# A change to a kernel

A Trainium2 kernel in raw Bass. Each change is traced through the code before it is run; then its result is given, and at the end why.

## The inputs

From the reference program:

~~~python
kernel_name = 'mk_cond_seq_d1_seqx_r2_fb3a59'
~~~

The reference program's inputs, by name, type and shape:

~~~text
x: float32 [4, 1024, 512]
cond_1024: float32 [4, 512]
mask_BxS_bk1: bool [4, 1024]
L0_cond_qkv_w: float32 [1536, 512]
L0_cond_qkv_b: float32 [1536]
L0_cond_proj_w: float32 [512, 512]
L0_cond_proj_b: float32 [512]
L0_cond_fc1_w: float32 [2048, 512]
L0_cond_fc1_b: float32 [2048]
L0_cond_fc2_w: float32 [512, 2048]
L0_cond_fc2_b: float32 [512]
L0_cond_ada_w: float32 [3072, 512]
L0_cond_ada_b: float32 [3072]
~~~

## The kernel

This version passes the check below. Parts that the changes do not touch are left out, as marked.

~~~python
from contextlib import ExitStack
import concourse.bass as bass
from concourse import mybir
F32 = mybir.dt.float32
F32R = mybir.dt.float32r
U8 = mybir.dt.uint8
ALU = mybir.AluOpType
ACT = mybir.ActivationFunctionType
AX_X = mybir.AxisListType.X
B, S, C = 4, 1024, 512
HEADS, HD, HIDDEN = 16, 32, 2048
EPS = 1e-6
P = 128
KT = C // P
TT = S // P
G = C // P
HG = HEADS // G
JT = HIDDEN // G // P
N = 512
HALVES = S // N
TILES = HG * TT
STACK = 3 * HD
MASK_ROW = STACK
# ... lines 24 to 37 left out
EARLY = HG - 1
# ... lines 39 to 43 left out
KEY_ORDER = [(0, 0), (0, 1), (0, 2), (1, 0), (1, 1), (0, 3), (1, 2), (1, 3)] + [(kt, h) for kt in range(2, TT) for h in range(HG)]
LAST_STORES = ((0, 4), (4, 6), (6, 7), (7, 8))
def known(index, value):
    return isinstance(index, int) and index == value
def fillers(n, with_mlp):
    if with_mlp:
        values = [("v", half, k) for half in range(HALVES) for k in range(KT)]
        paired = [("fc2", tt, term) for terms in ((0, 1), (2,)) for tt in range(2) for term in terms]
        slots = list(enumerate(values + paired + [("fc2", tt, term) for tt in range(2, TT - 2) for term in range(3)]))
        slots += [(27, ("fc2", TT - 2, 0)), (29, ("fc2", TT - 1, 0))]
        slots += [(TILES + 2 * i + term - 1, ("fc2", TT - 2 + i, term)) for i in range(2) for term in (1, 2)]
    elif n == G - 1:
        slots = [(4 * (c * KT + f), ("ada", 3 + c, f)) for c in range(2) for f in range(KT)]
        slots += [(t, ("v", half, k)) for half in range(HALVES) for k, t in enumerate(((5, 6, 7, 9), (17, 18, 19, 21))[half])]
        slots += [(t, ("proj", tt, 0)) for tt, t in enumerate((1, 3, 11, 13, 15, 23, 25, 27))]
    else:
        groups = [(what, half) for what in ("q", "k", "v") for half in range(HALVES)]
        pieces = []
        for index, (what, half) in enumerate(groups):
            pieces += [(what, half, k) for k in range(KT)]
# ... lines 64 to 70 stand in the diff
        at.setdefault(t, []).append((what, i, part))
        due[(what, i)] = t + 1
    return at, {t: [u for u in due if due[u] == t] for t in due.values()}
def tail_half(n, what, i):
    if n is None:
        return i % 2
    if n == G - 1:
        return 0 if what == "ada" else 1
    return (i + 1) % 2 if what == "proj" and i < 6 else i % 2
def held_earlier(n, what, i):
    order = []
    for units in (fillers(n, False)[0][t] for t in sorted(fillers(n, False)[0])):
        order += [(w, j) for w, j, part in units if part == 0]
    same = [u for u in order[:order.index((what, i))] if tail_half(n, *u) == tail_half(n, what, i)]
# ... lines 85 to 103 left out
def weighed_after(j):
# ... lines 105 to 107 left out
    return (0, 0) if j == HG * 2 - 1 else None
def keys_through(kt):
    return 1 + max(j for j, (k, h) in enumerate(KEY_ORDER) if k == kt)
def block_kernel(nc, x, cond_t, mask, wqkv, wproj, wfc1, wfc2, proj_b, fc2_b, ada_wt, ada_bt, ada_bg, out):
    x1_dram = nc.dram_tensor("x1_dram", (B, S, C), F32, kind="Internal").ap()
    gate_dram = nc.dram_tensor("gate_dram", (B, 2 * C), F32, kind="Internal").ap()
    bias_dram = nc.dram_tensor("bias_dram", (B, C), F32, kind="Internal").ap()
    with ExitStack() as ctx:
        def sb(name, shape, dt=F32):
            return ctx.enter_context(nc.sbuf_tensor(name, shape, dt))
        def sem(name):
            return ctx.enter_context(nc.semaphore(name))
# ... lines 120 to 122 left out
        x_next = sb("x_next", [P, TT, C])
        mlp_acc = sb("mlp_acc", [P, TT, C])
        h1_hi = sb("h1_hi", [P, KT, S], F32R)
        h1_lo = sb("h1_lo", [P, KT, S], F32R)
        k_st = sb("k_st", [P, HG, S], F32R)
        v_tok = sb("v_tok", [P, TT, P])
        mask_u8 = sb("mask_u8", [P, S], U8)
        ident = sb("ident", [P, P])
        head_sel = sb("head_sel", [2 * HG, P], F32R)
# ... lines 132 to 136 left out
        head_ones = max_rows[0:2 * HG, :]
        mod_all = sb("mod_all", [P, B, NMOD])
        mod = sb("mod", [P, NMOD])
        eps_col = sb("eps_col", [P, 1])
        table_warm = sb("table_warm", [P, 1])
# ... lines 142 to 155 left out
        (h2_hi, h2_lo), (ada_w,), (alt_q, alt_k) = in_turn(
            [("h2_hi", [P, KT, S], F32R), ("h2_lo", [P, KT, S], F32R)],
            [("ada_w", [P, 4, KT, C], F32)],
            [("alt_q", [P, HG, S], F32R), ("alt_k", [P, HG, S], F32R)],
        )
        ctx.enter_context(nc.sbuf_tensor("h2_region", [P, 2 * KT * S], F32))
        big = in_turn(
            [(f"u_{part}{j}", [P, S], F32R)
             for part, j in (("lo", 1), ("lo", 2), ("lo", 3), ("hi", 1), ("lo", 0), ("hi", 2), ("hi", 3), ("hi", 0))],
            [("probs", [P, 2 * HG, S], F32)],
            [("qf", [P, S], F32), ("q_lo", [P, S], F32R), ("k_hi", [P, S], F32R), ("q_hi", [P, S], F32R),
             ("u_lo0_room", [P, S], F32), ("kf", [P, S], F32), ("k_lo", [P, S], F32R)],
        )
        (u_lo1, u_lo2, u_lo3, u_hi1, u_lo0, u_hi2, u_hi3, u_hi0), (probs,), (qf, q_lo, k_hi, q_hi, _, kf, k_lo) = big
        u_hi, u_lo = (u_hi0, u_hi1, u_hi2, u_hi3), (u_lo0, u_lo1, u_lo2, u_lo3)
        ctx.enter_context(nc.sbuf_tensor("big_region", [P, 2 * HG * S], F32))
        (w_hi,), (den_bc, den_row) = in_turn(
            [("w_hi", [P, FC1_W], F32R)],
            [("den_bc", [P, S], F32), ("den_row", [2 * HG, S], F32R)],
# ... lines 175 to 184 left out
        (q_st,), (w2_hi, w2_lo), (_, w2_in) = in_turn(
            [("q_st", [P, HG, S], F32R)],
# ... lines 187 to 189 left out
        ctx.enter_context(nc.sbuf_tensor("q_region", [P, HG * S], F32))
        v_ch = sb("v_ch", [P, S])
        (attn_ch,), (gate1, row2) = in_turn(
            [("attn_ch", [P, S], F32)],
            [("gate1", [P, C], F32), ("row2", [P, C], F32)],
        )
        ctx.enter_context(nc.sbuf_tensor("attn_region", [P, S], F32))
        pair = [ctx.enter_context(nc.psum_tensor(f"pair{i}", [P, S], F32)) for i in range(3)]
        tail = ctx.enter_context(nc.psum_tensor("tail", [P, S], F32))
        consts_ready = sem("consts_ready")
        ident_zero = sem("ident_zero")
        stacks_primed = sem("stacks_primed")
        alt_primed = sem("alt_primed")
        small_loaded = sem("small_loaded")
        ada_loaded = [sem(f"ada_loaded{i}") for i in range(6)]
        silu_step = sem("silu_step")
        silu_exp = sem("silu_exp")
        silu_ready = sem("silu_ready")
        ada_done = sem("ada_done")
# ... lines 209 to 214 stand in the diff
        mask_spread = sem("mask_spread")
        mod_ready = [sem("mod1_ready"), sem("mod2_ready")]
        acc_loaded = sem("acc_loaded")
        var_ready = [sem("var1_ready"), sem("var2_ready")]
        std_ready = [sem("std1_ready"), sem("std2_ready")]
        norm_ready = [sem("norm1_ready"), sem("norm2_ready")]
        norm_t = [sem("norm1_t"), sem("norm2_t")]
        even_out = [sem("even1_out"), sem("even2_out")]
        odd_out = [sem("odd1_out"), sem("odd2_out")]
        norm_step = sem("norm1_step")
# ... lines 225 to 245 left out
        qk_w_ready = sem("qk_w_ready")
# ... lines 247 to 250 left out
        k_full_ready = sem("k_full_ready")
        q_hi_ready = sem("q_hi_ready")
        k_hi_ready = sem("k_hi_ready")
# ... lines 254 to 256 left out
        v_ch_ready = sem("v_ch_ready")
        v_t = sem("v_t")
        v_ready = sem("v_ready")
        q_loaded = [sem(f"q_stack_loaded{h}") for h in range(HG)]
        k_loaded = [sem(f"k_stack_loaded{h}") for h in range(HG)]
# ... lines 262 to 266 left out
        stat_ready = sem("stat_ready")
# ... lines 268 to 292 left out
        def row_block(dram, b):
            return dram[bass.ds(b, 1)].rearrange("o (t p) c -> p (o t) c", p=P)
        ada_late = mlp_acc[:, :, :].rearrange("p (i k) c -> p i k c", i=2)
        def ada(i):
            return ada_late[:, i - 3] if i in (3, 4) else ada_w[:, {0: 0, 1: 1, 2: 2, 5: 3}[i]]
# ... lines 298 to 316 left out
        def place(units, what, i):
            return pair[units.index((what, i)) % 3]
# ... lines 319 to 328 left out
                step(b * G, 0, b * G - G, b, ln2=b - 1)
                with eng.Fori(1, G - 1) as g:
                    step(b * G + g, g, b * G + g - G, b)
                step(b * G + G - 1, G - 1, b * G - 1, b, ln1=ln1, fin=b - 1)
            for b in range(1, B - 1):
                batch(b, b + 1)
            batch(B - 1, None)
        @block.sync
        def _(sp):
            sp.dma_start(cond[:, :], cond_t).then_inc(small_loaded, 16)
# ... lines 339 to 349 stand in the diff
                sp.dma_start(st[part * HD:(part + 1) * HD, h, :].bitcast(F32),
                             src[h * HD:(h + 1) * HD, :].bitcast(F32)).then_inc(loaded[h], 16)
            def stack_q(n):
                sp.wait_ge(q_hi_ready, n + 1)
                for part in (0, 1):
                    for h in range(HG):
                        stack_rows(q_hi, stacks(n)[0], part, h, q_loaded)
# ... lines 357 to 365 stand in the diff
                        sp.wait_ge(k_lo_ready, n + 1)
                    stack_rows(k_lo, stacks(n)[1], 1, h, k_loaded)
            def load_fc2(m, g):
                for c in range(JT):
                    sp.wait_ge(fc1_full, JT * HALVES * m + JT + c + 1)
                    sp.dma_start(w_in[:, c * C:(c + 1) * C], at(wfc2, g)[:, c * C:(c + 1) * C]).then_inc(chunk_loaded[c], 16)
            def load_fc1(m, g):
                sp.wait_ge(fc2_full, TT * m)
                sp.dma_start(w_in[:, :], at(wfc1, g)).then_inc(raw_loaded, 16)
            def load_gate(b):
                sp.dma_start(gate1[:, :], gate_dram[bass.ds(b, 1), 0:C].broadcast_to((P, C))).then_inc(gate1_loaded, 16)
            def load_bias(b):
                sp.dma_start(row2[:, :], bias_dram[bass.ds(b, 1), :].broadcast_to((P, C))).then_inc(bias_loaded, 16)
# ... lines 379 to 381 left out
            def load_wqkv(n):
                sp.wait_ge(v_ch_ready, HALVES * n)
                sp.dma_start(qkv_in[:, :], at(wqkv, n % G)).then_inc(wqkv_loaded, 16)
            def late_rows_and_denominators(n):
                for late, heads in ((0, slice(0, EARLY)), (1, slice(EARLY, HG))):
                    sp.wait_ge(stat_t_ready, 3 * n + late + 1)
                    sp.dma_start(stacks(n)[0][MAX_ROW:MAX_ROW + 2, heads, :].bitcast(F32).rearrange("r h (t j) -> r (h t) j", j=P),
                                 max_rows[turns[late][2], :]).then_inc(rows_loaded[late], 16)
                sp.wait_ge(stat_t_ready, 3 * n + 3)
                sp.dma_start(den_row[:, :].bitcast(F32).rearrange("h (t j) -> h t j", j=P),
                             den_rows[0:2 * TILES, :]).then_inc(den_loaded, 16)
# ... lines 393 to 400 stand in the diff
                    sp.dma_start(x_next[:, :, :], row_block(x, 1)).then_inc(x_loaded, 16)
                    for i in (3, 4):
                        sp.dma_start(ada(i), ada_wt[i]).then_inc(ada_loaded[i], 16)
                    sp.dma_start(w_proj[:, :], at(wproj, 0)).then_inc(wproj_loaded, 16)
                    sp.wait_ge(ada_done, 4)
                    sp.wait_ge(mask_rows, 2)
                    sp.dma_start(alt_k[STACK:STACK + 3, :, :].bitcast(F32), k_st[STACK:STACK + 3, :, :].bitcast(F32)).then_inc(alt_primed, 16)
                    sp.dma_start(alt_q[MASK_ROW:MASK_ROW + 1, :, :].bitcast(F32), q_st[MASK_ROW:MASK_ROW + 1, :, :].bitcast(F32)).then_inc(alt_primed, 16)
                    sp.wait_ge(gates_ready, 3)
                    sp.dma_start(gate_dram, gate_rows[:, :]).then_inc(gates_stored, 16)
# ... lines 411 to 414 left out
                if n < G - 1:
                    stack_q(n + 1)
                    stack_k(n + 1)
                else:
                    sp.wait_ge(k_full_ready, HALVES * (n + 1))
                    sp.dma_start(mask_u8[:, :], mask[ln1:ln1 + 1].broadcast_to((P, S))).then_inc(mask_loaded, 16)
                late_rows_and_denominators(n)
                if n < G - 1:
                    load_wqkv(n + 2)
# ... lines 424 to 426 left out
                if n == G - 1:
                    load_fc1(0, 0)
                    sp.wait_ge(ada_done, 6)
                    sp.dma_start(mlp_acc[:, :, :], fc2_b.broadcast_to((P, TT, C))).then_inc(mlp_acc_loaded, 16)
            def step(n, g, m, b, ln1=None, ln2=None, fin=None):
# ... lines 432 to 434 left out
                last_batch = known(b, B - 1)
                stack_q(n)
                if ln2 is not None:
                    sp.wait_ge(proj_added, TT * G * b)
                    sp.dma_start(row_block(x1_dram, ln2), attn_acc[:, :, :]).then_inc(x1_stored, 16)
                stack_k(n)
                if ln1 is not None:
                    sp.dma_start(mask_u8[:, :], mask[bass.ds(ln1, 1)].broadcast_to((P, S))).then_inc(mask_loaded, 16)
                if not (last_batch and known(g, G - 1)):
                    sp.wait_ge(v_ch_ready, HALVES * (n + 1))
# ... lines 445 to 447 left out
                if ln2 is not None:
                    load_bias(b)
                    sp.wait_ge(mask_rows, 2 * (b + 1))
                    for st in (k_st, q_st):
                        sp.dma_start(st[MASK_ROW:MASK_ROW + 1, 1:HG, :].bitcast(F32),
                                     st[MASK_ROW:MASK_ROW + 1, 0:1, :].broadcast_to((1, HG - 1, S)).bitcast(F32)).then_inc(mask_spread, 16)
                load_fc2(m, g)
                if ln2 is not None:
                    sp.wait_ge(x1_stored, 16 * b)
                    sp.dma_start(attn_acc[:, :, :], row_block(x, b)).then_inc(acc_loaded, 16)
# ... lines 458 to 460 left out
                if fin is not None:
                    sp.dma_start(x_next[:, :, :], row_block(x1_dram, fin)).then_inc(x1_again, 16)
                    sp.dma_start(row2[:, :], gate_dram[bass.ds(fin, 1), C:2 * C].broadcast_to((P, C))).then_inc(x1_again, 16)
                late_rows_and_denominators(n)
                load_fc1(m + 1, g + 1 if not known(g, G - 1) else 0)
                if ln2 is not None and not last_batch:
                    sp.wait_ge(even_low[1], TT // 2 * b)
                    sp.wait_ge(odd_low[1], TT // 2 * b)
                    sp.dma_start(x_next[:, :, :], row_block(x, b + 1)).then_inc(x_loaded, 16)
                if fin is not None:
                    sp.wait_ge(final_ready, b)
                    sp.dma_start(row_block(out, fin), mlp_acc[:, :, :]).then_inc(out_stored, 16)
                    sp.wait_ge(out_stored, 16 * b)
                    sp.dma_start(mlp_acc[:, :, :], fc2_b.broadcast_to((P, TT, C))).then_inc(mlp_acc_loaded, 16)
# ... lines 475 to 480 left out
            sp.dma_start(spare_row, gate_dram[B - 1:B, C:2 * C].broadcast_to((P, C))).then_inc(x1_again, 16)
# ... lines 482 to 487 left out
            for first, end in LAST_STORES:
                sp.wait_ge(final_ready, B - 1 + end)
                sp.dma_start(row_block(out, B - 1)[:, first:end, :], mlp_acc[:, first:end, :]).then_inc(out_stored, 16)
# ... lines 491 to 502 left out
        def _(pool):
            nc.gpsimd.memset(ident[:, :], 0.0).then_inc(ident_zero, 1)
            nc.gpsimd.memset(head_ones[:, :], 0.0).then_inc(ident_zero, 1)
            nc.gpsimd.memset(eps_col[:, :], EPS).then_inc(ident_zero, 1)
# ... lines 507 to 510 left out
            nc.gpsimd.affine_select(out=sel, in_=sel, compare_op=ALU.not_equal, fill=1.0,
                                    base=0, pattern=[[-1, HG], [0, HD]], channel_multiplier=1).then_inc(ident_zero, 1)
            pool.wait_ge(ident_zero, 4)
            nc.gpsimd.affine_select(out=sel, in_=sel, compare_op=ALU.not_equal, fill=1.0,
                                    base=-HG, pattern=[[-1, HG], [0, HD]], channel_multiplier=1).then_inc(ident_zero, 1)
# ... lines 516 to 529 left out
            def norm_low(which, b, tiles):
                for t in tiles:
                    pool.wait_ge(even_split[which], TT // 2 * b + t // 2 + 1)
                    cols = slice(t * P, (t + 1) * P)
                    nc.gpsimd.tensor_tensor(lows[which][:, :, cols], x_next[:, t, :].rearrange("p (k c) -> p k c", c=P),
# ... lines 535 to 538 left out
            def qk_weights_low(n):
                pool.wait_ge(qk_w_hi_ready, n + 1)
                qkv_low(0)
                qkv_low(1).then_inc(qk_w_ready, 1)
            def v_weights_low(n):
                pool.wait_ge(v_w_hi_ready, n + 1)
                qkv_low(2).then_inc(v_w_ready, 1)
            def q_low(n):
                pool.wait_ge(q_hi_ready, n + 1)
                nc.gpsimd.tensor_tensor(q_lo[:, :], qf[:, :], q_hi[:, :].bitcast(F32), ALU.subtract).then_inc(q_lo_ready, 1)
            def k_low(n):
# ... lines 550 to 555 stand in the diff
                    done = nc.gpsimd.tensor_tensor(attn_acc[:, t, :], attn_acc[:, t, :], row2[:, :], ALU.add)
                done.then_inc(acc_ready, 1)
            def gate_projection(n, b):
                pool.wait_ge(wproj_loaded, 16 * (n + 1))
                pool.wait_ge(gate1_loaded, 16 * (n + 1))
                nc.gpsimd.tensor_tensor(w_proj[:, :], w_proj[:, :], gate1[:, :], ALU.mult).then_inc(wproj_gated, 1)
            def finish(b):
                pool.wait_ge(x1_again, 32 * b)
                pool.wait_ge(fc2_added, TT * G * b)
                for t in range(TT):
                    done = nc.gpsimd.tensor_tensor(mlp_acc[:, t, :], mlp_acc[:, t, :], row2[:, :], ALU.mult)
                done.then_inc(mlp_gated, 1)
                pool.wait_ge(mlp_gated, b)
                for t in range(TT):
                    done = nc.gpsimd.tensor_tensor(mlp_acc[:, t, :], mlp_acc[:, t, :], x_next[:, t, :], ALU.add)
                done.then_inc(final_ready, 1)
            def step(n, g, m, b, ln1=None, ln2=None, fin=None):
                more = not (known(b, B - 1) and known(g, G - 1))
                if m is not None or known(n, 0):
                    q_low(n)
                    if ln2 is not None:
                        norm_low(1, ln2, range(0, TT // 2, 2))
                    k_low(n)
                if known(n, 0):
                    qk_weights_low(1)
                    v_weights_low(1)
                if m is None and n < G - 1:
                    pool.wait_ge(q_full_ready, HALVES * (n + 2))
                    nc.gpsimd.tensor_copy(q_hi[:, :], qf[:, :]).then_inc(q_hi_ready, 1)
                    q_low(n + 1)
                    pool.wait_ge(k_full_ready, HALVES * (n + 2))
                    nc.gpsimd.tensor_copy(k_hi[:, :], kf[:, :]).then_inc(k_hi_ready, 1)
                    k_low(n + 1)
                if ln2 is not None:
                    norm_low(1, ln2, range(TT // 2, TT, 2))
                if ln1 is not None:
                    norm_low(0, ln1, range(0, TT // 2, 2))
                if m is not None and more:
                    v_weights_low(n + 1)
                if ln1 is not None:
# ... lines 596 to 598 left out
                if known(g, 0):
# ... lines 600 to 610 left out
                elif known(g, G - 1):
# ... lines 612 to 624 left out
        def norm_evacuate(eng_is_act, which, b, t):
            for k in range(KT):
                src, o = norm_place(which, t)
                src = src[:, o + k * P:o + (k + 1) * P]
                dst = x_next[:, t, k * P:(k + 1) * P] if eng_is_act else src
# ... lines 630 to 637 left out
        def _(act):
            act.wait_ge(small_loaded, 64)
            nc.scalar.activation(silu[:, :], cond[:, :], ACT.Exp, scale=-1.0).then_inc(silu_exp, 1)
            def standard_deviation(which, b, part=None):
                ts = token_tiles(part)
                act.wait_ge(var_ready[which], b + 1 if part is None else 2 * b + part + 1)
                nc.scalar.activation(std[:, ts], mean_var[:, ts, 1], ACT.Sqrt, bias=eps_col[:, 0:1]).then_inc(std_ready[which], 1)
            def v_out(n, half, place):
                act.wait_ge(v_full, HALVES * n + half + 1)
                nc.scalar.activation(v_ch[:, half * N:(half + 1) * N], tail_place(place), ACT.Identity,
                                     bias=qkv_in[:, QKV_W + 2:QKV_W + 3]).then_inc(v_ch_ready, 1)
            def normalize2(b, m):
                act.wait_ge(w_ready, 2 * JT * m + JT)
                nc.scalar.activation(table_warm[:, :], eps_col[:, 0:1], ACT.Sqrt)
                for part in range(2):
                    standard_deviation(1, b, part)
                    act.wait_ge(norm2_shift, 2 * b + part + 1)
                    for t in range(TT)[token_tiles(part)]:
                        nc.scalar.activation(x_next[:, t, :], attn_acc[:, t, :], ACT.Identity, bias=shift[:, t:t + 1],
# ... lines 657 to 659 left out
            def even_high(which, b, tiles):
                for t in tiles:
                    evacuate(which, b, t)
                    act.wait_ge(even_out[which], TT // 2 * b + t // 2 + 1)
                    nc.scalar.activation(highs[which][:, :, t * P:(t + 1) * P],
                                         x_next[:, t, :].rearrange("p (k c) -> p k c", c=P), ACT.Copy).then_inc(even_split[which], 1)
            def gelus(m, alone=False, more=False, n=None, ln1=None, mask_b=None):
                for i in range(JT * HALVES):
                    j, half = i % JT, i // JT
                    act.wait_ge(fc1_full, JT * HALVES * m + i + 1)
                    if i == 1 and not alone:
                        for h in range(HG):
                            act.wait_ge(q_loaded[h], 16 * 3 * (n + 1))
                    if i == 2 and not alone:
                        act.wait_ge(k_lo_ready, n + 1)
                    if i == 3 and not alone:
                        for h in range(HG):
                            act.wait_ge(k_loaded[h], 16 * 3 * (n + 1))
# ... lines 678 to 684 left out
                    if more and i == V_SPLIT_AFTER:
                        v_weights_high(n + 1)
# ... lines 687 to 691 left out
            def v_weights_high(n):
                act.wait_ge(wqkv_loaded, 16 * (n + 1))
                nc.scalar.activation(qkv_hi[:, 2 * N:3 * N], qkv_in[:, 2 * N:3 * N], ACT.Copy).then_inc(v_w_hi_ready, 1)
# ... lines 695 to 699 left out
            def mask_rows_of_head(b, h):
                act.wait_ge(mask_loaded, 16 * (b + 1))
                row = mask_u8[MASK_ROW:MASK_ROW + 1, :]
                nc.scalar.activation(k_st[MASK_ROW:MASK_ROW + 1, h, :], row, ACT.Copy, scale=NEG, bias=-NEG)
                nc.scalar.activation(q_st[MASK_ROW:MASK_ROW + 1, h, :], row, ACT.Copy).then_inc(mask_rows, 2)
# ... lines 705 to 707 left out
                act.wait_ge(chunk_loaded[c], 16 * (m + 1))
                nc.scalar.activation(hi[:, cols], raw[:, cols], ACT.Copy).then_inc(w_hi_ready, 1)
            def evacuate(which, b, t):
                if t == 0:
                    act.wait_ge(mod_ready[which], 2 * b + 2 if which else b + 1)
                act.wait_ge(norm_t[which], TT * b + t + 1)
                norm_evacuate(True, which, b, t)
            def set_mask_rows(b):
                act.wait_ge(mask_loaded, 16 * (b + 1))
                act.wait_ge(stacks_primed, 1)
# ... lines 718 to 726 stand in the diff
                    q_high(0)
                    k_high(0)
                    for half in range(HALVES):
                        v_out(0, half, half)
                    return
                if n == 1:
                    standard_deviation(0, 1)
                act.wait_ge(v_t, n + 1)
                nc.scalar.activation(v_tok[:, :, :].rearrange("p t c -> p (t c)"), pair[V_PAIR][:, :], ACT.Copy).then_inc(v_ready, 1)
                if ln1 is not None:
# ... lines 737 to 743 left out
            def step(n, g, m, b, ln1=None, ln2=None, fin=None):
                if m is None:
                    lone_start(n, ln1)
                else:
# ... lines 748 to 757 left out
                    gelus(m, False, not (known(b, B - 1) and known(g, G - 1)), n, ln1, b if ln2 is not None else None)
                more = not (known(b, B - 1) and known(g, G - 1))
                due = fillers(n, m is not None)[1]
                units = query_units() + key_units()
                def moved_out(t):
                    for what, half in due.get(t, ()):
                        if what == "v" and more:
                            if known(n, 0) and half == 0:
                                act.wait_ge(gates_stored, 32)
                            v_out(n + 1, half, tail_half(None if m is not None else n, what, half))
# ... lines 768 to 778 left out
                if m is None and n < G - 1:
                    for h in range(HG):
                        act.wait_ge(q_loaded[h], 16 * 3 * (n + 2))
                        act.wait_ge(k_loaded[h], 16 * 3 * (n + 2))
                for j, (kt, h) in enumerate(KEY_ORDER):
# ... lines 784 to 788 left out
                    nc.scalar.activation(probs[:, (kt % 2) * HG + h, :], place(units, "key", j)[:, :], ACT.Exp).then_inc(exp_done, 1)
# ... lines 790 to 801 left out
        def _(dve):
# ... lines 803 to 822 left out
            def gate_row(row):
                nc.vector.tensor_tensor(gate_rows[:, row * C:(row + 1) * C], tail_place(row)[0:B, :],
                                        gate_bias[:, row * C:(row + 1) * C], ALU.add).then_inc(gates_ready, 1)
            def gated_bias_row():
                dve.wait_ge(gates_ready, 1)
                nc.vector.tensor_tensor(gate_bias[:, 0:C], gate_rows[:, 0:C], row2[0:B, :], ALU.mult).then_inc(gates_ready, 1)
            def pick_mod(which, b, part=None):
                if not known(b, 0):
                    dve.wait_ge(even_out[which], TT // 2 * b)
                vecs = slice(2 * KT * which, 2 * KT * (which + 1))
                if part is not None:
# ... lines 834 to 841 stand in the diff
                for t in range(TT):
                    last = nc.vector.bn_aggr(mean_var[:, t, :], bn6[:, t, :])
                last.then_inc(var_ready[0], 1)
            def normalize1(b):
                dve.wait_ge(std_ready[0], b + 1)
                nc.vector.reciprocal(rstd[:, :], std[:, :]).then_inc(norm_step, 1)
                dve.wait_ge(norm_step, 3 * b + 2)
                nc.vector.scalar_tensor_tensor(out=shift[:, :], in0=mean_var[:, :, 0], scalar=-1.0, in1=rstd[:, :],
                                               op0=ALU.mult, op1=ALU.mult).then_inc(norm_step, 1)
                dve.wait_ge(norm_step, 3 * b + 3)
                for t in range(TT):
                    nc.vector.tensor_scalar(x_next[:, t, :], x_next[:, t, :], rstd[:, t:t + 1], shift[:, t:t + 1],
                                            ALU.mult, ALU.add).then_inc(norm_ready[0], 1)
            def add_and_variance2(n, b, part):
# ... lines 856 to 858 left out
                for i, t in enumerate(ts):
# ... lines 860 to 899 left out
            def qk_weights_high(n):
                dve.wait_ge(wqkv_loaded, 16 * n + 16)
                nc.vector.tensor_scalar(qkv_in[:, 0:N], qkv_in[:, 0:N], SCALE, None, ALU.mult)
                nc.vector.tensor_scalar(qkv_in[:, QKV_W:QKV_W + 1], qkv_in[:, QKV_W:QKV_W + 1], SCALE, None, ALU.mult).then_inc(wq_scaled, 1)
                nc.vector.tensor_copy(qkv_hi[:, N:2 * N], qkv_in[:, N:2 * N])
                dve.wait_ge(wq_scaled, n + 1)
                nc.vector.tensor_copy(qkv_hi[:, 0:N], qkv_in[:, 0:N]).then_inc(qk_w_hi_ready, 1)
            def v_weights_high(n):
                nc.vector.tensor_copy(qkv_hi[:, 2 * N:3 * N], qkv_in[:, 2 * N:3 * N]).then_inc(v_w_hi_ready, 1)
            variance1(0)
            normalize1(0)
            qk_weights_high(0)
            v_weights_high(0)
            dve.wait_ge(ada_done, 2)
# ... lines 914 to 947 left out
            def mask_half(n, i, half, src):
                dst, ready = ((qf, q_full_ready), (kf, k_full_ready))[i]
                cols = slice(half * N, (half + 1) * N)
                dve.wait_ge(qkv_full, 2 * HALVES * n + HALVES * i + half + 1)
                nc.vector.scalar_tensor_tensor(out=dst[:, cols], in0=src,
                                               scalar=qkv_in[:, QKV_W + i:QKV_W + i + 1], in1=mask_u8[:, cols],
                                               op0=ALU.add, op1=ALU.mult).then_inc(ready, 1)
            def mask_q_or_k(n, i):
                for half in range(HALVES):
                    mask_half(n, i, half, pair[(Q_PAIR, K_PAIR)[i]][:, half * N:(half + 1) * N])
            def step(n, g, m, b, ln1=None, ln2=None, fin=None):
                if known(n, 0):
                    mask_q_or_k(n, 0)
# ... lines 961 to 973 stand in the diff
                    odd_high(0, ln1, (1, 3))
                    odd_high(0, ln1, (5, 7))
                if m is not None:
                    if ln2 is not None:
                        dve.wait_ge(mask_loaded, 16 * (b + 1))
                    mask_q_or_k(n, 0)
                    if ln2 is not None:
                        last_projection_and_norm2(n - 1, ln2)
                    if ln1 is not None:
                        pick_mod(0, ln1)
# ... lines 984 to 991 left out
                    if not known(g, 0):
# ... lines 993 to 1003 left out
                more = not (known(b, B - 1) and known(g, G - 1))
                due = fillers(n, m is not None)[1]
                units = query_units() + key_units()
                def max_split(i, first, end):
# ... lines 1008 to 1012 left out
                    nc.vector.tensor_tensor(max_cols[:, low], neg_max[:, first:end], max_cols[:, high], ALU.subtract).then_inc(stat_ready, 1)
                def turned_out(i):
                    _, rows, which = turns[i]
                    if i == 0:
                        dve.wait_ge(consts_ready, 2)
                        if not known(n, 0):
                            dve.wait_ge(den_loaded, 16 * n)
                    if i == 2:
                        dve.wait_ge(rows_loaded[0], 16 * (n + 1))
                        dve.wait_ge(rows_loaded[1], 16 * (n + 1))
                    dve.wait_ge(stat_turned, 3 * n + i + 1)
                    nc.vector.tensor_copy(rows[which, :], place(units, "turn", i)[which, 0:P]).then_inc(stat_t_ready, 1)
                def filled(t):
                    for what, i in due.get(t, ()):
                        if what == "fc2":
# ... lines 1028 to 1039 stand in the diff
                        u_last_low(m)
                    filled(t)
                    dve.wait_ge(score_full, TILES * n + t + 1)
                    nc.vector.tensor_reduce(neg_max[:, t:t + 1], place(units, "score", t)[:, :], AX_X, ALU.max,
                                            negate=True).then_inc(neg_max_ready, 1)
                    if t == EARLY_TILES - 1:
                        max_split(0, 0, EARLY_TILES)
                    if t == TURN0_AFTER + 1:
                        turned_out(0)
                max_split(1, EARLY_TILES, TILES)
                turned_out(1)
# ... lines 1051 to 1057 left out
                nc.vector.tensor_tensor(den_cols[:, TILES:2 * TILES], inv_den[:, :], den_cols[:, 0:TILES],
                                        ALU.subtract).then_inc(stat_ready, 1)
# ... lines 1060 to 1064 left out
                if m is None and n < G - 1:
                    qk_weights_high(n + 2)
                    v_weights_high(n + 2)
                elif m is not None and more:
                    qk_weights_high(n + 1)
                if known(n, 0) or ln2 is not None and not known(b, B - 1):
                    variance1(b + 1)
                if known(n, 1):
# ... lines 1073 to 1075 left out
                if known(g, 0):
# ... lines 1077 to 1102 left out
        def _(pe):
            pe.wait_ge(silu_ready, 1)
            sl = silu[:, :].rearrange("p (k b) -> p k b", b=B)
            def modulate_column(i, f):
                if f == 0:
                    pe.wait_ge(ada_loaded[i], 16)
                col = ((i if i < 2 else i - 1) * KT + f) * B
                for k in range(KT):
                    last = nc.tensor.matmul(tail[:, col:col + B], ada(i)[:, k, f * P:(f + 1) * P], sl[:, k, :],
                                            start=k == 0, stop=k == KT - 1)
                if f == KT - 1:
                    last.then_inc(ada_done, 1)
            def modulate_row(i, k, half):
                if k == 0:
                    pe.wait_ge(ada_loaded[i], 16)
                last = nc.tensor.matmul(tail_place(half)[0:B, :], sl[:, k, :], ada(i)[:, k, :], start=k == 0, stop=k == KT - 1)
                if k == KT - 1:
                    last.then_inc(ada_done, 1)
            def transpose_tile(which, b, t):
                src = x_next
# ... lines 1123 to 1130 left out
            def fc1(m, i, h2_lo_at=None):
# ... lines 1132 to 1137 left out
                for a, (w, h) in enumerate(((w_lo, h2_hi), (w_hi, h2_hi), (w_hi, h2_lo))):
# ... lines 1139 to 1157 left out
            def three_terms(dst, i, half, k):
                cols = slice((i * KT + k) * P, (i * KT + k + 1) * P)
                w_low = qkv_lo[:, cols]
                for a, (w, h) in enumerate(((w_low, h1_hi), (qkv_hi[:, cols], h1_hi), (qkv_hi[:, cols], h1_lo))):
# ... lines 1162 to 1174 left out
            def fc2_term(tt, term, u, w, half, alone=False):
# ... lines 1176 to 1180 left out
                elif term == 0 and tt == TT - 1 and not alone:
# ... lines 1182 to 1215 left out
            pe.wait_ge(qk_w_ready, 1)
            pe.wait_ge(even_low[0], TT // 4)
            pe.wait_ge(odd_low[0], TT // 4)
            def step(n, g, m, b, ln1=None, ln2=None, fin=None):
                if known(n, 0):
# ... lines 1221 to 1223 left out
                if m is not None or known(n, 0):
# ... lines 1225 to 1228 left out
                if m is not None or known(n, 0):
                    query_or_key(K_PAIR, 0)
                    if ln2 is None:
                        query_or_key(K_PAIR, 1)
                if known(n, 0):
                    for half in range(HALVES):
                        for k in range(KT):
                            v_piece(0, half, k, half)
                pe.wait_ge(v_ch_ready, HALVES * (n + 1))
                if ln2 is not None:
                    pe.wait_ge(proj_added, TT * n)
# ... lines 1240 to 1249 stand in the diff
                    for tt in range(TT):
                        if tt == 2:
                            pe.wait_ge(v_ready, n + 1)
                        if tt >= 4:
                            pe.wait_ge(proj_added, TT * n - TT + tt - 3)
                        project(n - 1, (tt,))
                if ln2 is not None:
                    pe.wait_ge(q_full_ready, HALVES * (n + 1))
                    for t in range(TT // 2):
                        transpose_tile(1, ln2, t)
# ... lines 1260 to 1282 left out
                elif ln1 is not None:
# ... lines 1284 to 1289 left out
                pe.wait_ge(mask_rows, 2 * (b + 1))
                if ln2 is not None:
                    pe.wait_ge(mask_spread, 32 * b)
                pe.wait_ge(q_full_ready, HALVES * (n + 1))
                pe.wait_ge(k_full_ready, HALVES * (n + 1))
                if m is not None:
                    pe.wait_ge(v_ready, n + 1)
                more = not (known(b, B - 1) and known(g, G - 1))
                at = fillers(n, m is not None)[0]
                if m is not None and not known(g, 0):
                    pe.wait_ge(proj_added, TT * n)
# ... lines 1301 to 1308 stand in the diff
                        if kt == 0:
                            if m is not None:
                                pe.wait_ge(fc2_added, TT * (m + 1))
                            elif n > 0:
                                pe.wait_ge(proj_added, TT * n)
                            pe.wait_ge(v_ch_ready, HALVES * (n + 2) if more else HALVES * (n + 1))
                        pe.wait_ge(exp_done, 2 * TILES * n + TILES + keys_through(kt))
                    for h in range(HG):
                        last = nc.tensor.matmul(tail[h * HD:(h + 1) * HD, half * N:(half + 1) * N],
                                                v_tok[:, kt, h * HD:(h + 1) * HD],
                                                probs[:, (kt % 2) * HG + h, half * N:(half + 1) * N],
                                                start=kt == 0, stop=kt == TT - 1)
                    last.then_inc(probs_used, 1)
                def free_half(what, i):
                    earlier, j = held_earlier(n, what, i) or (None, None)
# ... lines 1324 to 1330 stand in the diff
                        pe.wait_ge((q_full_ready, k_full_ready)[earlier == "k"], HALVES * (n + 1) + j + 1)
                    elif earlier == "v":
                        pe.wait_ge(v_ch_ready, HALVES * (n + 1) + j + 1)
                def fill(t):
                    for what, i, part in at.get(t, ()):
                        half = tail_half(None if m is not None else n, what, i)
                        if m is None and part == 0:
                            free_half(what, i)
                        if what == "fc2":
                            if i < 2 and part == 0 and more:
                                pe.wait_ge(v_ch_ready, HALVES * (n + 1) + i + 1)
                            fc2_piece(m, i, part)
                        elif what == "proj":
# ... lines 1344 to 1350 stand in the diff
                        elif more:
                            if m is not None and part == 0:
                                pe.wait_ge(u_ready, JT * HALVES * (m + 1) - 1 + i)
                            if ln1 is not None and part == 0:
                                pe.wait_ge(even_low[0], TT // 2 * ln1 + TT // 4 * (i + 1))
                                pe.wait_ge(odd_low[0], TT // 2 * ln1 + TT // 4 * (i + 1))
                            v_piece(n + 1, i, part, half)
                for p, (what, i) in enumerate(units):
                    if p >= 3:
                        before, prev = units[p - 3]
                        if before == "score":
                            pe.wait_ge(exp_done, 2 * TILES * n + prev + 1)
                        elif before == "key":
                            pe.wait_ge(exp_done, 2 * TILES * n + TILES + prev + 1)
                        elif before == "turn":
# ... lines 1366 to 1377 left out
                    if what == "score":
                        h, qt = i // TT, i % TT
                        if qt == 0:
                            pe.wait_ge(q_loaded[h], 16 * 3 * (n + 1))
                            pe.wait_ge(k_loaded[h], 16 * 3 * (n + 1))
# ... lines 1383 to 1387 left out
                    elif what == "turn":
                        pe.wait_ge(stat_ready, 3 * n + i + 1)
                        nc.tensor.transpose(dst[:, 0:P], turns[i][0][:, :], ident[:, :]).then_inc(stat_turned, 1)
                    elif what == "key":
# ... lines 1392 to 1409 left out
                if more and (m is not None or n == G - 1):
                    pe.wait_ge(qk_w_ready, n + 2)
# ... lines 1412 to 1438 left out
def kernel(x, cond_1024, mask_BxS_bk1, L0_cond_qkv_w, L0_cond_qkv_b, L0_cond_proj_w, L0_cond_proj_b,
# ... lines 1440 to 1452 left out
    ada = np.asarray(L0_cond_ada_w).reshape(6, C, KT, P).transpose(0, 3, 2, 1)
    ada_b = np.asarray(L0_cond_ada_b).reshape(6, KT, P)
    arrays = {
        "x": rows(x),
        "cond_t": rows(np.asarray(cond_1024).reshape(B, KT, P).transpose(2, 1, 0).reshape(P, KT * B)),
        "mask": rows(mask_BxS_bk1),
# ... lines 1459 to 1464 left out
        "ada_wt": rows(ada),
# ... lines 1466 to 1470 left out
    out = nc.dram_tensor("out_x", (B, S, C), F32, kind="ExternalOutput").ap()
# ... lines 1472 to 1474 left out
~~~

## The check

Each version is built for the chip and then run in the instruction-level simulator with its race detector on. The run must end, and the outputs must be finite and agree with the reference within bounds. A version can fail by a data race, a semaphore race, a deadlock, NaN or inf, wrong values, a read of memory that it has not written, or a refusal by the build. The simulator fills memory that was never written with NaN and refuses most reads of bytes that still belong to an earlier tile.

## Change 1, to the kernel above

~~~diff
--- before.py
+++ after.py
@@ -64,7 +64,10 @@
             if n:
                 pieces.insert(len(pieces) - 2, ("proj", index, 0))
         slots = list(enumerate(pieces))
-        if n:
+        if n == 0:
+            slots = [(HALVES * KT - 2 + t, piece) for t, piece in slots]
+            slots += [(half * KT + k, ("row", half, k)) for half in range(HALVES) for k in range(KT)]
+        else:
             slots += [(TILES + 2 * (tt - len(groups)), ("proj", tt, 0)) for tt in range(len(groups), TT)]
     at, due = {}, {}
     for t, (what, i, part) in sorted(slots):
@@ -209,6 +212,7 @@
         gates_ready = sem("gates_ready")
         mod_step = sem("mod_step")
         gates_stored = sem("gates_stored")
+        x_first = sem("x_first")
         x_loaded = sem("x_loaded")
         mask_loaded = sem("mask_loaded")
         mask_rows = sem("mask_rows")
@@ -339,11 +343,12 @@
             sp.dma_start(ada_bias[:, :], ada_bt).then_inc(small_loaded, 16)
             sp.dma_start(gate_bias[:, :], ada_bg.broadcast_to((B, 2 * C))).then_inc(small_loaded, 16)
             sp.dma_start(row2[0:B, :], proj_b[0].broadcast_to((B, C))).then_inc(small_loaded, 16)
-            sp.dma_start(x_next[:, :, :], row_block(x, 0)).then_inc(x_loaded, 16)
             sp.dma_start(ada(0), ada_wt[0]).then_inc(ada_loaded[0], 16)
+            sp.dma_start(mask_u8[:, :], mask[0:1].broadcast_to((P, S))).then_inc(mask_loaded, 16)
+            sp.dma_start(x_next[:, 0:TT // 2, :], row_block(x, 0)[:, 0:TT // 2, :]).then_inc(x_first, 16)
+            sp.dma_start(x_next[:, TT // 2:TT, :], row_block(x, 0)[:, TT // 2:TT, :]).then_inc(x_loaded, 16)
+            sp.dma_start(ada(1), ada_wt[1]).then_inc(ada_loaded[1], 16)
             sp.dma_start(qkv_in[:, :], at(wqkv, 0)).then_inc(wqkv_loaded, 16)
-            sp.dma_start(ada(1), ada_wt[1]).then_inc(ada_loaded[1], 16)
-            sp.dma_start(mask_u8[:, :], mask[0:1].broadcast_to((P, S))).then_inc(mask_loaded, 16)
             for i in (2, 5):
                 sp.dma_start(ada(i), ada_wt[i]).then_inc(ada_loaded[i], 16)
             def stack_rows(src, st, part, h, loaded):
@@ -357,9 +362,11 @@
                 sp.wait_ge(q_lo_ready, n + 1)
                 for h in range(HG):
                     stack_rows(q_lo, stacks(n)[0], 2, h, q_loaded)
-            def stack_k(n):
+            def stack_k(n, weights=None):
                 sp.wait_ge(k_hi_ready, n + 1)
                 for h in range(HG):
+                    if weights is not None and h == 2:
+                        load_wqkv(weights)
                     stack_rows(k_hi, stacks(n)[1], 0, h, k_loaded)
                     stack_rows(k_hi, stacks(n)[1], 2, h, k_loaded)
                     if h == 0:
@@ -393,8 +400,7 @@
             def lone_step(n, ln1):
                 if n == 0:
                     stack_q(0)
-                    stack_k(0)
-                    load_wqkv(1)
+                    stack_k(0, 1)
                     sp.dma_start(attn_acc[:, :, :], row_block(x, 0)).then_inc(acc_loaded, 16)
                     sp.wait_ge(even_low[0], TT // 2)
                     sp.wait_ge(odd_low[0], TT // 2)
@@ -550,6 +556,8 @@
                 pool.wait_ge(k_hi_ready, n + 1)
                 nc.gpsimd.tensor_tensor(k_lo[:, :], kf[:, :], k_hi[:, :].bitcast(F32), ALU.subtract).then_inc(k_lo_ready, 1)
             def start_sums(b):
+                if known(b, 0):
+                    pool.wait_ge(stat_ready, 3)
                 pool.wait_ge(acc_loaded, 16 * (b + 1))
                 pool.wait_ge(bias_loaded, 16 * (b + 1))
                 for t in range(TT):
@@ -718,9 +726,10 @@
                 row = mask_u8[MASK_ROW:MASK_ROW + 1, :].unsqueeze(1).broadcast_to((1, HG, S))
                 nc.scalar.activation(k_st[MASK_ROW:MASK_ROW + 1, :, :], row, ACT.Copy, scale=NEG, bias=-NEG).then_inc(mask_rows, 1)
                 nc.scalar.activation(q_st[MASK_ROW:MASK_ROW + 1, :, :], row, ACT.Copy).then_inc(mask_rows, 1)
+            set_mask_rows(0)
             act.wait_ge(consts_ready, 2)
+            nc.scalar.activation(table_warm[:, :], eps_col[:, 0:1], ACT.Sqrt)
             standard_deviation(0, 0)
-            set_mask_rows(0)
             even_high(0, 0, range(0, TT, 2))
             def lone_start(n, ln1):
                 if n == 0:
@@ -834,8 +843,13 @@
                     vecs = slice((2 * which + part) * KT, (2 * which + part + 1) * KT)
                 nc.vector.tensor_copy(mod[:, vecs], mod_all[:, bass.ds(b, 1), vecs].rearrange("p o f -> p (o f)")).then_inc(mod_ready[which], 1)
             def variance1(b):
-                dve.wait_ge(x_loaded, 16 * b + 16)
+                if known(b, 0):
+                    dve.wait_ge(x_first, 16)
+                else:
+                    dve.wait_ge(x_loaded, 16 * b + 16)
                 for t in range(TT):
+                    if known(b, 0) and t == TT // 2:
+                        dve.wait_ge(x_loaded, 16)
                     last = nc.vector.bn_stats(bn6[:, t, :], x_next[:, t, :])
                 last.then_inc(norm_step, 1)
                 dve.wait_ge(norm_step, 3 * b + 1)
@@ -961,13 +975,6 @@
                     mask_q_or_k(n, 1)
                     dve.wait_ge(v_t, 1)
                     nc.vector.tensor_copy(v_tok[:, :, :].rearrange("p t c -> p (t c)"), pair[V_PAIR][:, :]).then_inc(v_ready, 1)
-                    dve.wait_ge(ada_done, 3)
-                    gate_row(0)
-                    gated_bias_row()
-                    dve.wait_ge(ada_done, 4)
-                    gate_row(1)
-                    qk_weights_high(1)
-                    v_weights_high(1)
                 elif m is None and ln1 is not None:
                     pick_mod(0, ln1)
                     dve.wait_ge(mod_ready[0], ln1 + 1)
@@ -1028,12 +1035,20 @@
                             fc2_add(m, i, i % 2)
                         elif what == "proj":
                             add_projection((i,), n - 1, b, beside_scores=True)
+                        elif what == "row":
+                            dve.wait_ge(ada_done, 3 + i)
+                            gate_row(i)
+                            if i == 1:
+                                gated_bias_row()
                         elif what in ("q", "k"):
                             mask_half(n + 1, 0 if what == "q" else 1, i, tail_place(tail_half(n, what, i)))
                         elif what == "ada" and i == 4:
                             dve.wait_ge(ada_done, 6)
                             modulation(1)
                 for t in range(TILES):
+                    if known(n, 0) and t == 2:
+                        qk_weights_high(1)
+                        v_weights_high(1)
                     if m is not None and t == 1:
                         u_last_high(m)
                     if m is not None and t == 2:
@@ -1240,10 +1255,6 @@
                 for t in range(TT):
                     last = nc.tensor.transpose(pair[V_PAIR][:, t * P:(t + 1) * P], v_ch[:, t * P:(t + 1) * P], ident[:, :])
                 last.then_inc(v_t, 1)
-                if known(n, 0):
-                    for half, i in enumerate((2, 5)):
-                        for k in range(KT):
-                            modulate_row(i, k, half)
                 if m is not None and not known(g, 0):
                     pe.wait_ge(q_full_ready, HALVES * (n + 1))
                     pe.wait_ge(wproj_gated, n)
@@ -1301,8 +1312,6 @@
                 if m is None:
                     if n % 2:
                         pe.wait_ge(alt_primed, 32)
-                    if n < G - 1:
-                        pe.wait_ge(qk_w_ready, n + 2)
                 units = query_units() + key_units()
                 def weigh(kt, half):
                     if half == 0:
@@ -1324,7 +1333,9 @@
                     if earlier is None and n > 0:
                         pe.wait_ge(attn_ready, HALVES * n)
                     elif earlier is None:
-                        pe.wait_ge(gates_ready, 3)
+                        pe.wait_ge(v_ch_ready, i + 1)
+                    if earlier == "row":
+                        pe.wait_ge(gates_ready, j + 1)
                     if earlier == "proj":
                         pe.wait_ge(proj_added, TT * (n - 1) + j + 1)
                     elif earlier in ("q", "k"):
@@ -1344,7 +1355,11 @@
                             if i == 0:
                                 pe.wait_ge(wproj_gated, n)
                             project(n - 1, (i,), beside_scores=True)
+                        elif what == "row":
+                            modulate_row((2, 5)[i], part, half)
                         elif what in ("q", "k"):
+                            if what == "q" and i == 0 and part == 0:
+                                pe.wait_ge(qk_w_ready, n + 2)
                             query_or_key_piece(0 if what == "q" else 1, i, part, tail_place(half))
                         elif what == "ada":
                             modulate_column(i, part)
~~~

### Trace

1. The diff in order.
 - `fillers`, n == 0: pieces shift by 6, and "row" pieces take t = 0..7 (`tail` halves).
 - New semaphore `x_first`.
 - Prologue DMAs reordered: mask earlier, `x_next` split in two, `ada(1)` before `qkv_in`.
 - `stack_k(n, weights)`: `load_wqkv(1)` now sits before head 2 of the k stacks (`qkv_in`, `k_hi`, `k_lo`).
 - `start_sums(0)` waits `stat_ready` 3.
 - ACT: `set_mask_rows(0)` moves up and a Sqrt warm-up is added (`table_warm`).
 - `variance1(0)` waits `x_first`, then `x_loaded`.
 - DVE: gate rows move to `filled`, weight splits to t == 2.
 - PE: the `modulate_row` block moves into `fill`; the `qk_w_ready` wait moves to the first q piece; `free_half` gets a "row" case.

2. Slots for n == 0. There are 6 groups of 4 pieces, so 24 pieces at t = 6..29. Row 0 takes t = 0..3 and row 1 takes t = 4..7. At t = 6 the sorted order is ("q",0,0), then ("row",1,2). Dues: row0 4, row1 8, q0 10, q1 14, k0 18, k1 22, v0 26, v1 30. All are below TILES = 32, so the tail is drained before `weigh`, which also waits `v_ch_ready` 4.

3. Do halves of `tail` collide? `tail_half(0, what, i)` is i % 2. Row 0 and q0 use half 0; row 1 and q1 use half 1. The halves are separate 2 KiB banks, so the q0 group open beside row 1 at t = 6 and 7 does not clear its bits. The Trainium skill's PSUM page puts the zero region at one bank by quadrants. For q0, the last earlier holder is row 0, so PE waits `gates_ready` 1. For q1 it is row 1, wait 2. `gate_row(0)` reads bank 0 while PE writes bank 1. Row 0 itself waits `v_ch_ready` 1, and PE already passed 2. Ordered.

4. Gate counts. `ada_done` is 2 after the columns, then 3 and 4 from the rows. DVE waits `3 + i`, giving 3 at due 4 and 4 at due 8. `gates_ready` goes 1, 2, then 3 by `gated_bias_row`, which runs after both rows. It writes `gate_bias[:, 0:C]`, already read by `gate_row(0)`; `gate_row(1)` reads the other half. Its input `gate_rows[:, 0:C]` comes from increment 1, and both increments come from DVE in order. SP stores after 3. The bytes of `gate_rows` and `gate_bias` are declared in left-out lines. ACT's `gates_stored` 32 before `v_out(1, 0)` stays in place.

5. Can the delayed work form a cycle? DVE at t == 2 waits `wqkv_loaded` 32. SP issues it after `k_lo_ready` 1 and `v_ch_ready` 2, neither of which needs scores. Pool then raises `qk_w_ready` 2, and PE needs it only at t = 6. SP waits `ada_done` 4 after issuing every stack, so scores 0..7 can run. `gates_ready` 3 comes at DVE t = 8, and ACT needs `gates_stored` only at 26. No cycle appears.

6. Is `qkv_in` overwritten too early by the moved load? `k_lo_ready` 1 implies both k masks done with their bias column; `q_lo_ready` covers q; `v_ch_ready` 2 covers the v bias and all matmuls of group 0, hence the earlier low splits. `qkv_hi` is rewritten only after that load. Closed by `sp.wait_ge(v_ch_ready, HALVES * n)` and the wait at h == 0.

7. Are the k stacks of heads 2 and 3 read before Pool rewrites `k_hi`? Pool copies `kf` into `k_hi` after `k_full_ready` 4, at DVE due 22. PE has by then waited `k_loaded[2]` (t = 16), but `k_loaded[3]` only at t = 24. Formerly these DMAs were issued ahead of `load_wqkv(1)`, whose completion DVE awaited; now head 3's come after it. The Trainium skill's DMA page says completion on one queue is not FIFO, so the old order was no guarantee either. In the old slots k1 fell due at 16, before the `k_loaded[2]` wait was needed, and q1 at 8 with only head 0 awaited; that version passes. The printed lines thus leave head 3's read without a semaphore edge in either version. In time, head 3's small DMAs follow one weight load, while the rewrite lies about twenty score tiles later. This stays the main risk: a checker crediting queue order would flag it.

8. `x_next` split. DVE waits `x_first` 16 before tiles 0..3 and `x_loaded` 16 before tile 4. Each semaphore has one DMA then; the next `x_loaded` increment comes only after `even_low` and `odd_low`. `normalize1` follows on DVE. Fully covered.

9. ACT prologue. `set_mask_rows(0)` waits `mask_loaded` and `stacks_primed`. Who raises the latter is not printed; nothing printed makes it depend on the standard deviation. `table_warm` follows `consts_ready` 2, the same wait that precedes the `eps_col` read in `standard_deviation`. Sqrt and a [P,1] SBUF output are legal on ScalarE.

10. `start_sums(0)`. `stat_ready` 3 is DVE's denominator step in step 0. Pool's copies for group 1 precede it in Pool order, as the visible step shows, and ACT's key-phase stack waits need only Pool work that precedes it. `attn_ch` shares bytes with `row2`, but its writer needs the turned denominators, later than `stat_ready` 3; its guards are left out. No visible step before `stat_ready` 3 awaits `acc_ready`.

11. The removed PE wait before scores. For n = 1 and 2, q0 part 0 is at t = 0, so the wait keeps its effect. For n = 0 it precedes the first group-1 product. DVE's write of `qf` for group 1 still follows Pool's `q_low(0)` through `qk_w_ready` 2.

12. Weighing. Bank use, counts and cycles close. The riskiest access is Pool's `k_hi` rewrite against head 3's stack DMA; no semaphore line closes it, only the distance in time, while `k_loaded[2]` closes head 2. As the base version passes with a comparable gap, a pass is the likelier forecast, with a data race as the alternative.

Verdict before the run: it passes the check (chance of passing: 62 in 100).

### Result

The version failed with a data race.

~~~text
RaceCondition: Single-core race (core 0)
WRITE(k_hi) without proper synchronization with prior op READ(k_hi) that updates k_stack_loaded3 to 32, but this WRITE only waited on k_stack_loaded3 >= 0. The prior op is SDMA packets on HWDGE queue of SP (qSPDynamicHW) engines 0,1,2,3,4,5,6,7,8,9,10,11,12,13,14,15 (#35 on engine 0).
Prior Instruction I-92 :  SP DMACopy out=[dt.float32@k_st_set+265216:[[4096, 32], [1, 1024]]] in=[dt.float32@k_hi_set+98304:[[1024, 32], [1, 1024]]] queue=qSPDynamicHW mode=Copy oob_is_err=True cce_op=AluOpType.bypass single_packet=False ant_dge_precooked=False  update:S[k_stack_loaded3]+=16
Current Instruction I-1049 :  PL TensorCopy wait:S[k_full_ready]>=4 out=[dt.float32r@k_hi_set:[[1024, 128], [1, 1024]]] in=[dt.float32@kf_set:[[1024, 128], [1, 1024]]]  update:S[k_hi_ready]++1
~~~

## Trying a fix

Step 7 found this fault. I-92 is head 3's second `k_hi` stack copy (increment to 32) and I-1049 is Pool's copy for group 1. Pool needs `k_loaded[HG - 1]` at 48, which also covers head 3's `k_lo` read before `k_low(n + 1)`.

~~~diff
--- before.py
+++ after.py
@@ -593,4 +593,5 @@
                     q_low(n + 1)
                     pool.wait_ge(k_full_ready, HALVES * (n + 2))
+                    pool.wait_ge(k_loaded[HG - 1], 16 * 3 * (n + 1))
                     nc.gpsimd.tensor_copy(k_hi[:, :], kf[:, :]).then_inc(k_hi_ready, 1)
                     k_low(n + 1)
~~~

Three increments of 16 per group make 48, 96 and 144. The next group's increments follow `k_hi_ready`, so they are ordered after the wait. SP issues the awaited copies without needing this Pool copy, so no cycle arises. Head 2 is closed by PE's wait at t = 16. The remaining risk is a later fault in the moved gate rows or the bias sums, whose guards are partly left out. Chance of passing: 85 in 100.

The patched version passed the check.

The run confirms that a wait for head 3's full count closes the reported race; the patched version was not run on a chip. The patch cures the fault and keeps the early weight load. Pool's `k_hi` copy may now be held until head 3 is stacked. For n = 1 and 2 the wait repeats an order that the later weight load already gives. PE could instead await `k_loaded[3]` before the last group 1 k piece.

## Why change 1 failed

Within one ring a later packet's write comes after an earlier packet's read; the Trainium skill's DMA page says as much of descriptors on one queue. In the passing kernel `stack_k(0)` stood before `load_wqkv(1)`, so `wqkv_loaded` 32, awaited by DVE and passed on to Pool through `qk_w_hi_ready`, covered every head's reads. A chip could be harmed, because no edge holds Pool back, but no version was run on one.

The trace in hindsight. Step 7 found the exact pair, kept it as the main risk, and then discounted it: "so the old order was no guarantee either". It took the DMA page's warning, that a later DMA on one engine says nothing of an earlier DMA's other engines, as covering this case. The message shows the stack DMA on engines 0 to 15, and the weight load over 128 partitions likely uses all 16 too, so its completion implied those reads. The claim of no edge "in either version" was false.

Step 12 then let "only the distance in time" count towards a pass. Its ground that the base version passes "with a comparable gap" was false too, since there the completion of the weight load closed the pair. Following the moved load to Pool would have shown heads 0 and 1 covered by `wqkv_loaded`, head 2 by PE's wait, and head 3 by nothing until the patched version added its wait. The step 5 and step 6 checks of cycles and of `qkv_in` are not contradicted by the result.

To carry over. When a DMA is moved ahead of others on its queue, list which overwrites relied on its completion semaphore to cover those others. Then require an order for each one, whatever the distance in time, such as a wait on the DMA's own full count, a wait that some other engine already made on it and passed on to the overwriting engine, or a wait on a later DMA that uses the same rings. The last covers the earlier DMA's reads.
